# A change to a kernel

A Trainium2 kernel in raw Bass. Each change is traced through the code before it is run; then its result is given, and at the end why.

## The inputs

From the reference program:

~~~python
kernel_name = 'mk_hybrid_d1_jaxref_r8_cb97f6'
~~~

The reference program's inputs, by name, type and shape:

~~~text
L0_attn_a_x: float32 [8, 512, 128]
L0_attn_a_wq: float32 [128, 128]
L0_attn_a_bq: float32 [128]
L0_attn_a_wk: float32 [128, 128]
L0_attn_a_bk: float32 [128]
L0_attn_a_wv: float32 [128, 128]
L0_attn_a_bv: float32 [128]
L0_attn_a_wp: float32 [128, 128]
L0_attn_a_bp: float32 [128]
L0_attn_b_W_attn: float32 [128, 384]
L0_attn_b_b_attn: float32 [384]
L0_attn_b_W_proj: float32 [128, 128]
L0_attn_b_b_proj: float32 [128]
L0_ffn_Wq: float32 [128, 512]
L0_ffn_Wk: float32 [128, 512]
L0_ffn_Ws: float32 [128, 40]
L0_ffn_Wd: float32 [128, 40]
L0_ffn_Wv: float32 [5, 128, 64]
L0_ffn_Wo: float32 [5, 64, 128]
~~~

## The kernel

This version passes the check below. Parts that the changes do not touch are left out, as marked.

~~~python
import numpy as np
import concourse.bass as bass
from concourse import mybir
from contextlib import ExitStack
def attention_and_mixture(nc, x, wa, wp, ba, bv, bp, tab, wqk, wgv, wo, ident_in, mask_in, out):
    F32, BF = mybir.dt.float32, mybir.dt.bfloat16
    ALU, ACT, AX = mybir.AluOpType, mybir.ActivationFunctionType, mybir.AxisListType
    B, T, C = x.shape
    P = 128
    NT = T // P
    ROUNDS = wa.shape[0]
    UNITS = ROUNDS * B
    HEAD, LAST = 3, UNITS + 3
    EPS = 1e-5
    HA, DA = 16, C // 16
    GA = 4
    SA = HA // GA
# ... lines 18 to 23 left out
    HF, DF, E = 8, 64, wo.shape[0] // 64
    GF = 2
    SF = HF // GF
# ... lines 27 to 30 left out
    ZCH = [(0, 128), (128, 256), (256, NX)]
# ... lines 32 to 40 left out
    NA_B = len(BANKS_A1)
    NF_B = GF * NT
    ctx = ExitStack()
    with ctx:
        def sb(name, shape, dt=F32):
            return ctx.enter_context(nc.sbuf_tensor(name, shape, dt))
# ... lines 47 to 52 left out
        class Signal:
            def __init__(self, name, per, unit=1, times=UNITS):
                self.sem = ctx.enter_context(nc.semaphore(name))
                self.per, self.unit, self.times = per, unit, times
                self.first = per * unit
            def at(self, j, n, lag=0):
                value = j * self.first + ((1 - lag) * self.per + n) * self.unit
                return min(max(value, 0), (self.times + 1) * self.first) if isinstance(j, int) else value
        ident = sb("ident", [P, P])
# ... lines 62 to 72 left out
        xnT = sb("xnT", [C, T])
# ... lines 74 to 85 left out
        PT = sb("PT", [P, 2, NA_B, 512])
# ... lines 87 to 94 left out
        stage = sb("stage", [P, 2, PAIRS, T])
        maskf = stage[:, 0, 0, 0:P]
        Qb = sb("Qb", [P, PAIRS, T], BF)
        Kb = sb("Kb", [P, PAIRS, T], BF)
        QF = sb("QF", [DF + 1, HF, T])
# ... lines 100 to 121 stand in the diff
        Y = pb("Y")
# ... lines 123 to 145 stand in the diff
        BEFORE1 = [sum(N_BANKS[i % NS] for i in range(AHEAD, AHEAD + s)) for s in range(NS)]
        m0_filled = Signal("m0_filled", len(M0_USES), times=LAST)
        m0_drained = Signal("m0_drained", len(M0_USES), times=LAST)
# ... lines 149 to 153 left out
        exps_done = Signal("exps_done", N1, times=LAST)
        y_filled = Signal("y_filled", NS, times=LAST)
        y_copied = Signal("y_copied", NS, times=LAST)
        NSET = 6
# ... lines 158 to 164 stand in the diff
        xrF_loaded = Signal("xrF_loaded", 1, 16)
        resA_stored = Signal("resA_stored", 1, 16)
        resF_stored = Signal("resF_stored", 1, 16)
# ... lines 168 to 170 left out
        rowsF_in = Signal("rowsF_in", SF, 16)
# ... lines 172 to 174 left out
        varA_ready = Signal("varA_ready", 1)
        varF_ready = Signal("varF_ready", 1)
        rstdA_ready = Signal("rstdA_ready", 1)
        rstdF_ready = Signal("rstdF_ready", 1)
        xnA_ready = Signal("xnA_ready", 1)
        xnF_ready = Signal("xnF_ready", 1)
        rot_ready = Signal("rot_ready", 2)
        part0_ready = Signal("part0_ready", 2)
        rest1_ready = Signal("rest1_ready", 2)
        part1_ready = Signal("part1_ready", 2)
        part2_ready = Signal("part2_ready", 2)
        nmb_ready = Signal("nmb_ready", SA)
        masked = Signal("masked", SA * NA_B)
        cast_done = Signal("cast_done", 2 * PAIRS)
# ... lines 189 to 195 stand in the diff
        lnF_chain = Signal("lnF_chain", 2)
        outA_chain = Signal("outA_chain", 1)
# ... lines 198 to 205 stand in the diff
            return (m0_filled if use in M0_USES else m1_filled).sem
        def is_free(use):
            return (m0_drained if use in M0_USES else m1_drained).sem
        def filled(k, use, lag=0):
            uses, signal = (M0_USES, m0_filled) if use in M0_USES else (M1_USES, m1_filled)
            return signal.sem, signal.at(k, uses.index(use) + 1, lag)
        def drained(k, use, lag=0):
            uses, signal = (M0_USES, m0_drained) if use in M0_USES else (M1_USES, m1_drained)
            return signal.sem, signal.at(k, uses.index(use) + 1, lag)
        def free_for(k, use, lag=0):
# ... lines 216 to 218 left out
        def parts_of(j):
            return dict(a=0 <= j - 1 < UNITS, f=0 <= j - 2 < UNITS, f_end=0 <= j - 3 < UNITS, a_prep=0 <= j < UNITS,
                        f_prep=0 <= j - 1 < UNITS)
# ... lines 222 to 330 left out
        def _(pe):
# ... lines 332 to 336 left out
            def iteration(j, a, f, f_end, a_prep, f_prep):
# ... lines 338 to 444 left out
                def value_transposes(slot):
# ... lines 446 to 450 left out
                    t = bank(use)
                    for i in range(NT):
                        last = nc.tensor.transpose(t[:, i * P:(i + 1) * P], ySB[:, i * P:(i + 1) * P], ident[:, :])
                    last.then_inc(is_full(use), 1)
                def denominators(slot):
                    g = (slot - 1) % NS - SA
# ... lines 457 to 467 stand in the diff
                    use = f"denT{g}"
                    if not has_values(slot):
                        return skip(use)
                    pe.wait_ge(*drained(j, f"den{g}"))
                    pe.wait_ge(*free_for(j, use))
# ... lines 473 to 479 stand in the diff
                        return skip(use)
                    if use == "A xnT":
                        pe.wait_ge(xnA_ready.sem, xnA_ready.at(j, 1))
                    else:
                        pe.wait_ge(xnF_ready.sem, xnF_ready.at(j, 1, 1))
                    pe.wait_ge(*free_for(j, use))
                    t = bank(use)
                    for i in range(NT):
                        last = nc.tensor.transpose(t[:, i * P:(i + 1) * P], xn[:, i, :], ident[:, :])
                    last.then_inc(is_full(use), 1)
                def a_project(use):
# ... lines 491 to 499 left out
                def a_project_values():
                    if not a_prep:
                        return skip("A v")
                    pe.wait_ge(*free_for(j, "A v"))
                    t = bank("A v")
                    for i in range(NT):
                        last = nc.tensor.matmul(t[:, i * C:(i + 1) * C], xnT[:, i * P:(i + 1) * P], wa_s[:, 4, :],
                                                start=True, stop=True)
                    last.then_inc(is_full("A v"), 1)
# ... lines 509 to 540 left out
                def f_gates(i):
                    use = f"F gate{i}"
                    if not f_prep:
                        return skip(use)
                    pe.wait_ge(*free_for(j, use))
                    t = bank(use)
                    nc.tensor.matmul(t[:, 0:NG + NX], xnT[:, i * P:(i + 1) * P], wgv_s[:, :],
                                     start=True, stop=True).then_inc(is_full(use), 1)
                def z_transposes(c):
# ... lines 550 to 558 left out
                    for i in range(NT):
                        zi = Z[:, i, :, :].rearrange("p e d -> p (e d)")
                        last = nc.tensor.transpose(t[0:hi - lo, i * P:(i + 1) * P], zi[:, lo:hi], ident[:, :])
                    last.then_inc(is_full(use), 1)
                def f_output():
# ... lines 564 to 569 left out
                    for i in range(NT):
                        for c, (lo, hi) in enumerate(ZCH):
                            last = nc.tensor.matmul(t[:, i * C:(i + 1) * C], ZT[0:hi - lo, c, i * P:(i + 1) * P],
                                                    wo_s[0:hi - lo, c, :], start=(c == 0), stop=(c == 2))
                    last.then_inc(is_full("F out"), 1)
                for slot in range(NS):
                    for b in range(STEPS):
                        if b < N_BANKS[slot]:
                            pass2(slot, b)
                        if b < N_BANKS[(slot + AHEAD) % NS]:
                            pass1(slot, b)
# ... lines 581 to 627 stand in the diff
                iteration(j, **ALL)
            for j in range(UNITS, LAST):
                iteration(j, **parts_of(j))
        @block.scalar
        def _(act):
            for s in (exps_done, y_copied, part0_ready, part1_ready, sig_e):
                act.sem_inc(s.sem, s.first)
            act.wait_ge(consts_loaded.sem, 16 * NSET)
            nc.scalar.activation(identb[:, :], ident[:, :], ACT.Copy).then_inc(consts_cast.sem, 1)
            nc.scalar.activation(maskb[:, :], maskf, ACT.Copy).then_inc(consts_cast.sem, 1)
            def iteration(j, a, f, f_end, a_prep, f_prep):
                def drain(use, dst, src):
                    act.wait_ge(*filled(j, use))
                    nc.scalar.activation(dst, src, ACT.Copy).then_inc(is_free(use), 1)
                def exps(slot, b):
# ... lines 643 to 651 stand in the diff
                def rows(group):
                    if not (a_prep if group == 0 else a if group < SA else f):
                        return
                    t = bank(f"rows{group}")
                    if group < SA:
                        act.wait_ge(rowsA_in.sem, rowsA_in.at(j, 2 * group, 1 if group else 0))
                        drain(f"rows{group}", mrowA[:, :], t[:, :].bitcast(BF)[0:2 * GA * NT, 0:P])
# ... lines 659 to 661 left out
                def part0(qk):
                    act.wait_ge(rot_ready.sem, rot_ready.at(j, qk + 1))
                    if qk == 0:
                        act.wait_ge(scattered.sem, scattered.at(j, 0))
                    nc.scalar.activation(parts[:, qk, 0, :], rot, ACT.Copy).then_inc(part0_ready.sem, 1)
                def part1(qk):
                    act.wait_ge(rest1_ready.sem, rest1_ready.at(j, qk + 1))
                    nc.scalar.activation(parts[:, qk, 1, :], rot2, ACT.Copy).then_inc(part1_ready.sem, 1)
                def f_stage(p):
                    if p == 0:
                        act.wait_ge(qf_in.sem, qf_in.at(j, 4, 2))
                    for i, use in enumerate((f"F q{p}", f"F k{p}")):
                        drain(use, stage[:, i, p, :], bank(use)[:, :])
                def f_gates(i):
                    use = f"F gate{i}"
                    if i == 0:
                        act.wait_ge(v_mult.sem, v_mult.at(j, v_mult.per, 2))
                    act.wait_ge(*filled(j, use))
                    nc.scalar.activation(gate[:, i, :, :].rearrange("p g e -> p (g e)"), bank(use)[:, 0:NG], ACT.Copy)
                    nc.scalar.activation(xv[:, i, :], bank(use)[:, NG:NG + NX], ACT.Copy).then_inc(is_free(use), 1)
                for slot in range(NS):
                    for b in range(STEPS):
# ... lines 684 to 729 stand in the diff
                                                 ACT.Exp, scale=-1.0).then_inc(sig_e.sem, 1)
            for j in range(HEAD):
# ... lines 732 to 737 left out
        def _(dve):
            for s in (m0_drained, m1_drained, s1_drained, resA_ready, resF_ready, varA_ready, varF_ready, xnA_ready,
                      xnF_ready, nmb_ready, cast_done, v_mult, z_mult, lnA_chain, lnF_chain, outA_chain, maxA_chain,
                      normA_chain, pick_chain, mix_chain):
                dve.sem_inc(s.sem, s.first)
            nc.vector.memset(Qs[:, :, :], 0.0).then_inc(dve_init.sem, 1)
            nc.vector.memset(Ks[:, :, :], 0.0).then_inc(dve_init.sem, 1)
            nc.vector.memset(Y[:, :], 0.0).then_inc(dve_init.sem, 1)
            nc.vector.memset(Vs[:, :, :, :], 1.0).then_inc(dve_init.sem, 1)
# ... lines 747 to 758 stand in the diff
                    dve.wait_ge(chain.sem, chain.at(j, 1, lag))
                    apart(dve)
                    for i in range(NT):
                        last = nc.vector.bn_aggr(mv[:, i, :], stats[:, i, :])
# ... lines 763 to 768 stand in the diff
                                                       ALU.subtract, ALU.mult)
                    last.then_inc(xn_ready.sem, 1)
                def rotate(qk, half):
                    use = (("A q", "A qp"), ("A k", "A kp"))[qk][half]
# ... lines 773 to 780 left out
                def a_values():
                    dve.wait_ge(y_filled.sem, y_filled.at(j, SA + 1))
                    dve.wait_ge(*filled(j, "A v"))
                    nc.vector.tensor_tensor(
                        Vs[:, :, :, 0:DA], bank("A v")[:, :].rearrange("p (t h d) -> p t h d", t=NT, h=HA),
                        bv_s[:, :].rearrange("p (h d) -> p h d", h=HA).unsqueeze(1).broadcast_to([P, NT, HA, DA]),
                        ALU.add).then_inc(is_free("A v"), 1)
# ... lines 788 to 826 left out
                def a_output():
# ... lines 828 to 833 left out
                    dve.wait_ge(*filled(j, "A out"))
                    flat = res[:, :, :].rearrange("p t c -> p (t c)")
                    nc.vector.tensor_tensor(flat, bank("A out")[:, :], flat, ALU.add).then_inc(resA_ready.sem, 1)
                    dve.wait_ge(resA_ready.sem, resA_ready.at(j, 1, 1))
                    dve.sem_inc(is_free("A out"), 1)
                def f_cast(p):
# ... lines 840 to 913 stand in the diff
                    dve.wait_ge(*filled(j, "F out"))
                    nc.vector.tensor_tensor(res[:, :, :].rearrange("p t c -> p (t c)"), bank("F out")[:, :],
                                            xr[:, :, :].rearrange("p t c -> p (t c)"), ALU.add).then_inc(resF_ready.sem, 1)
                    dve.wait_ge(resF_ready.sem, resF_ready.at(j, 1, 3))
                    dve.sem_inc(is_free("F out"), 1)
                for slot in range(NS):
                    nxt = (slot + 1) % NS
                    if nxt < SA and (a if nxt else a_prep):
                        split_maxima(nxt, 1 if nxt else 0)
                    for b in range(STEPS):
# ... lines 924 to 955 stand in the diff
                iteration(j, **ALL)
            for j in range(UNITS, LAST):
# ... lines 958 to 965 stand in the diff
                def mask(slot, b):
                    pool.wait_ge(exps_done.sem, exps_done.at(j, BEFORE2[slot] + b + 1))
                    apart(pool)
                    for h, kt, col in BANKS_A2[b]:
                        v = PT[:, slot % 2, b, col:col + P]
                        last = nc.gpsimd.affine_select(out=v, in_=v, compare_op=ALU.is_ge, fill=0.0, base=0,
                                                       pattern=[[1, P]], channel_multiplier=-1)
                    last.then_inc(masked.sem, 1)
                def rot_sum(qk):
                    for use in (("A q", "A qp"), ("A k", "A kp"))[qk]:
                        pool.wait_ge(*drained(j, use))
                    nc.gpsimd.tensor_tensor(rot, rot, rot2, ALU.add).then_inc(rot_ready.sem, 1)
                def rest1(qk):
                    pool.wait_ge(part0_ready.sem, part0_ready.at(j, qk + 1))
                    nc.gpsimd.tensor_tensor(rot2, rot, parts[:, qk, 0, :], ALU.subtract).then_inc(rest1_ready.sem, 1)
                def part2(qk):
# ... lines 982 to 1057 stand in the diff
                iteration(j, **ALL)
            for j in range(UNITS, LAST):
                iteration(j, **parts_of(j))
def kernel(L0_attn_a_x, L0_attn_a_wq, L0_attn_a_bq, L0_attn_a_wk, L0_attn_a_bk, L0_attn_a_wv, L0_attn_a_bv, L0_attn_a_wp,
# ... lines 1062 to 1066 left out
    B, T, C = x.shape
# ... lines 1068 to 1089 left out
    E, _, DH = Wv.shape
# ... lines 1091 to 1113 left out
~~~

## The check

Each version is built for the chip and then run in the instruction-level simulator with its race detector on. The run must end, and the outputs must be finite and agree with the reference within bounds. A version can fail by a data race, a semaphore race, a deadlock, NaN or inf, wrong values, a read of memory that it has not written, or a refusal by the build. The simulator fills memory that was never written with NaN and refuses most reads of bytes that still belong to an earlier tile.

## Change 1, to the kernel above

~~~diff
--- before.py
+++ after.py
@@ -100,22 +100,25 @@
         KF = sb("KF", [DF + 1, HF, T])
         gate = sb("gate", [P, NT, 2 * HF, E])
         xv = sb("xv", [P, NT, NX])
-        cmp_ = sb("cmp", [P, NT * 2 * HF, E, E], BF)
         pick = sb("pick", [P, NT, 2 * HF, E])
         wv_s = sb("wv_s", [P, NT, HF, E])
         Vf = sb("Vf", [P, NT, HF, DF])
         nmaxF = sb("nmaxF", [P, HF, NT])
         mrowF = sb("mrowF", [GF * NT, P])
-        ksum = sb("ksum", [P, GF, T])
-        rot, rot2 = ksum[:, 0, :], ksum[:, 1, :]
+        rotated = sb("rotated", [P, 2, T])
+        rot, rot2 = rotated[:, 0, :], rotated[:, 1, :]
+        cmp_ = rotated[:, :, :].rearrange("p a t -> p (a t)").bitcast(BF)[:, 0:NT * 2 * HF * E * E].rearrange(
+            "p (g a b) -> p g a b", a=E, b=E)
         ones = sb("ones", [P, 32])
-        dSB = sb("dSB", [2 * 32, T])
+        dSB = sb("dSB", [P, T])
+        denF = sb("denF", [P, NT, GF])
         recF = sb("recF", [P, NT, GF])
         wz = sb("wz", [P, NT, GF, E])
         Z = sb("Z", [P, NT, E, DF])
-        ztmp = sb("ztmp", [P, NT, E, DF])
-        vtmp = ztmp[:, :, :, :].rearrange("p t e d -> p (t e d)")[:, 0:2 * HF * DF].rearrange(
-            "p (j h d) -> p j h d", j=2, h=HF)
+        ztmp = sb("ztmp", [P, 2, NT, E, DF])
+        VBUF = 4
+        vtmp = ztmp[:, :, :, :, :].rearrange("p b t e d -> p (b t e d)")[:, 0:VBUF * HF * DF].rearrange(
+            "p (j h d) -> p j h d", j=VBUF, h=HF)
         ZT = stage[:, 0, 0:3, :]
         S1 = [pb("S1a"), pb("S1b"), pb("S1c")]
         S2 = [pb("S2a"), pb("S2b")]
@@ -123,23 +126,25 @@
         M0, M1 = pb("M0"), pb("M1")
         M0_USES = ["rows1", "den3", "denT3",
                    "rows2", "ZT0", "ZT2",
-                   "A xnT", "rows3", "A qp",
-                   "A kp", "rows4",
+                   "rows3", "A xnT", "A qp",
+                   "rows4", "A kp",
                    "rows5",
-                   "A yNT", "rows6", "den0", "denT0",
-                   "rows7", "den1", "F xnT", "denT1", "F k0", "F k1",
-                   "F k2", "F k3", "rows0", "den2", "F gate1", "denT2", "F gate3"]
+                   "rows6", "A yNT", "den0", "denT0",
+                   "rows7", "F xnT", "den1", "F k0", "denT1",
+                   "rows0", "F k1", "F k2", "F k3", "F gate1", "den2", "F gate3", "denT2"]
         M1_USES = ["YT7",
                    "ZT1", "F out", "YT0",
                    "A q", "YT1",
                    "A k", "YT2",
                    "YT3",
-                   "A out", "A v", "YT4",
-                   "F q0", "YT5", "F q1",
-                   "F q2", "F q3", "F gate0", "F gate2", "YT6"]
+                   "A v", "A out", "YT4",
+                   "F q0", "YT5",
+                   "F q1", "F q2", "F q3", "F gate0", "F gate2", "YT6"]
         N_BANKS = [NA_B] * SA + [NF_B] * SF
         NS = SA + SF
         STEPS = NA_B
+        V_STEPS = [(s, b) for s, bs in ((2, (0, 1, 2, 3, 4, 7, 8)), (3, (0, 1, 2, 3, 6, 7, 8)), (4, (0, 1, 2, 3, 4, 5)))
+                   for b in bs]
         N1 = sum(N_BANKS)
         AHEAD = 2
         BEFORE2 = [sum(N_BANKS[:s]) for s in range(NS)]
@@ -158,7 +163,7 @@
         consts_loaded = Signal("consts_loaded", NSET, 16)
         x_copied = Signal("x_copied", B, 16)
         consts_cast = Signal("consts_cast", 2)
-        dve_init = Signal("dve_init", 9)
+        dve_init = Signal("dve_init", 8)
         xlA_loaded = Signal("xlA_loaded", 1, 16)
         xlF_loaded = Signal("xlF_loaded", 1, 16)
         xrA_loaded = Signal("xrA_loaded", 3, 16)
@@ -189,7 +194,6 @@
         sig_e = Signal("sig_e", 1)
         v_mult = Signal("v_mult", NT * E)
         v_acc = Signal("v_acc", NT * (E - 1))
-        ksum_done = Signal("ksum_done", GF * SF)
         z_mult = Signal("z_mult", HF)
         z_acc = Signal("z_acc", HF - 1)
         lnA_chain = Signal("lnA_chain", 2)
@@ -198,8 +202,7 @@
         maxA_chain = Signal("maxA_chain", SA)
         normA_chain = Signal("normA_chain", SA)
         pick_chain = Signal("pick_chain", 6)
-        mix_chain = Signal("mix_chain", SF)
-        ksum_chain = Signal("ksum_chain", GF * SF * 2)
+        mix_chain = Signal("mix_chain", 2 * SF)
         def bank(use):
             return M0 if use in M0_USES else M1
         def is_full(use):
@@ -457,11 +460,13 @@
                     use = f"den{g}"
                     if not has_values(slot):
                         return skip(use)
-                    pe.wait_ge(ksum_done.sem, ksum_done.at(j, GF * (g + 1), 3 if slot == 0 else 2))
                     pe.wait_ge(*free_for(j, use))
                     t = bank(use)
-                    for h in range(GF):
-                        last = nc.tensor.matmul(t[32 * h:32 * h + 32, :], ones[:, :], ksum[:, h, :], start=True, stop=True)
+                    for kt in range(NT):
+                        for h in range(GF):
+                            lo = 32 * (2 * h + kt % 2)
+                            last = nc.tensor.matmul(t[lo:lo + 32, :], ones[:, :], PT[:, (SA + g) % 2, NT * h + kt, :],
+                                                    start=(kt < 2), stop=(kt >= 2), tile_position=(0, lo))
                     last.then_inc(is_full(use), 1)
                 def denominator_transposes(slot):
                     g = (slot - 1) % NS - SA
@@ -473,7 +478,7 @@
                     apart(pe)
                     t = bank(use)
                     for i in range(NT):
-                        last = nc.tensor.transpose(t[:, i * P:i * P + 64], dSB[:, i * P:(i + 1) * P], ident[0:64, 0:64])
+                        last = nc.tensor.transpose(t[:, i * P:(i + 1) * P], dSB[:, i * P:(i + 1) * P], ident[:, :])
                     last.then_inc(is_full(use), 1)
                 def xn_transposes(use, has):
                     if not has:
@@ -581,47 +586,46 @@
                         if b % 2 == 1 and b < 2 * NT:
                             values(slot, b // 2)
                         at = (slot, b)
-                        if at == (2, 1):
+                        if b == 2:
+                            rows((slot + 1) % NS)
+                        if at == (2, 3):
                             xn_transposes("A xnT", a_prep)
-                        if at == (3, 1):
+                        if at == (2, 5):
+                            a_project("A q")
+                        if at == (2, 6):
+                            a_project("A qp")
+                        if at == (3, 3):
                             a_project("A k")
-                        if at == (3, 2):
                             a_project("A kp")
-                        if at == (5, 2):
+                        if at == (5, 1):
+                            a_project_values()
+                        if at == (5, 4):
                             a_y_transposes()
-                        if slot == 7 and b in (1, 2):
-                            f_project(b + 1)
-                        if b == 3:
-                            rows((slot + 1) % NS)
-                        if at == (2, 4):
-                            a_project("A q")
-                        if b == 5 and slot in (0, 5, 6, 7):
-                            denominators(slot)
-                        if at == (2, 5):
-                            a_project("A qp")
                         if at == (5, 6):
                             a_output()
-                        if at == (6, 6):
+                        if at == (6, 5):
                             xn_transposes("F xnT", f_prep)
-                        if at == (1, 6):
+                        if at in ((6, 8), (7, 3), (7, 4), (7, 5)):
+                            f_project(((6, 8), (7, 3), (7, 4), (7, 5)).index(at))
+                        if at == (7, 6):
+                            f_gates(0)
+                            f_gates(1)
+                        if b == 7 and slot in (0, 5, 6, 7):
+                            denominators(slot)
+                        if at == (7, 8):
+                            f_gates(2)
+                            f_gates(3)
+                        if at == (1, 5):
                             z_transposes(0)
                             z_transposes(1)
+                        if at == (1, 6):
+                            z_transposes(2)
                         if at == (1, 7):
-                            z_transposes(2)
-                        if at == (1, 8):
                             f_output()
-                        if b == 8 and slot in (0, 5, 6, 7):
-                            denominator_transposes(slot)
-                        if at == (5, 8):
-                            a_project_values()
-                        if at == (6, 8):
-                            f_project(0)
-                        if slot == 7 and b >= 5 and b < 9:
-                            f_gates(b - 5)
                         if b == 9:
                             value_transposes(slot)
-                        if at == (6, 9):
-                            f_project(1)
+                            if slot in (0, 5, 6, 7):
+                                denominator_transposes(slot)
             for j in range(HEAD):
                 iteration(j, **parts_of(j))
             with pe.Fori(HEAD, UNITS) as j:
@@ -643,9 +647,6 @@
                     n = BEFORE2[slot] + b + 1
                     if b == 0:
                         act.wait_ge(y_filled.sem, y_filled.at(j, slot))
-                        if slot in (0, 1, 6, 7):
-                            g = (slot - 2) % NS - SA
-                            act.wait_ge(ksum_done.sem, ksum_done.at(j, GF * (g + 1), 3 if slot < 2 else 2))
                     act.wait_ge(s2_filled.sem, s2_filled.at(j, n))
                     nc.scalar.activation(PT[:, slot % 2, b, :], S2[(n - 1) % len(S2)][:, :], ACT.Exp,
                                          scale=SCALE_A if slot < SA else SCALE_F).then_inc(exps_done.sem, 1)
@@ -684,46 +685,43 @@
                         if b < N_BANKS[slot] and (a if slot < SA else f):
                             exps(slot, b)
                         at = (slot, b)
-                        if at == (2, 1) and a_prep:
+                        if b == 3:
+                            rows((slot + 1) % NS)
+                        if at == (2, 4) and a_prep:
                             act.wait_ge(*filled(j, "A v", 1))
                             act.wait_ge(*filled(j, "F gate3", 1))
                             drain("A xnT", xnT[:, :], bank("A xnT")[:, :])
-                        if at == (5, 3) and a:
+                        if at in ((2, 8), (3, 7)) and a_prep:
+                            part0(slot - 2)
+                        if at in ((3, 0), (3, 9)) and a_prep:
+                            part1(b // 9)
+                        if at == (5, 5) and a:
                             drain("A yNT", yT[:, :], bank("A yNT")[:, :])
-                        if slot == 7 and b in (1, 2) and f_prep:
-                            f_stage(b + 1)
-                        if b == 4:
-                            rows((slot + 1) % NS)
-                        if b == 6 and (f_end if slot == 0 else f if slot > 4 else False):
-                            use = f"den{(slot - 1) % NS - SA}"
-                            drain(use, dSB[:, :], bank(use)[0:64, :])
                         if at == (6, 6) and f_prep:
                             act.wait_ge(*filled(j, "A v"))
                             drain("F xnT", xnT[:, :], bank("F xnT")[:, :])
-                        if slot == 1 and b in (6, 7) and f_end:
-                            for c in ((0, 1), (2,))[b - 6]:
+                        if at in ((6, 8), (7, 3), (7, 4), (7, 5)) and f_prep:
+                            f_stage(((6, 8), (7, 3), (7, 4), (7, 5)).index(at))
+                        if at == (7, 6) and f_prep:
+                            f_gates(0)
+                            f_gates(1)
+                        if b == 8 and (f_end if slot == 0 else f if slot > 4 else False):
+                            use = f"den{(slot - 1) % NS - SA}"
+                            drain(use, dSB[:, :], bank(use)[:, :])
+                        if at == (7, 8) and f_prep:
+                            f_gates(2)
+                            f_gates(3)
+                        if slot == 1 and b in (5, 6) and f_end:
+                            for c in ((0, 1), (2,))[b - 5]:
                                 lo, hi = ZCH[c]
                                 if c == 0:
                                     act.wait_ge(qf_in.sem, qf_in.at(j, 4, 2))
                                 drain(f"ZT{c}", ZT[0:hi - lo, c, :], bank(f"ZT{c}")[0:hi - lo, :])
-                        if at == (2, 8) and a_prep:
-                            part0(0)
-                        if at == (3, 0) and a_prep:
-                            part1(0)
-                        if at == (3, 5) and a_prep:
-                            part0(1)
-                        if at == (3, 8) and a_prep:
-                            part1(1)
                         if b == 8 and (f_end if slot == 0 else a if slot <= SA else f):
                             act.wait_ge(y_filled.sem, y_filled.at(j, slot + 1))
                             nc.scalar.activation(ySB[:, :], Y[:, :], ACT.Copy).then_inc(y_copied.sem, 1)
-                        if at == (6, 8) and f_prep:
-                            f_stage(0)
-                        if slot == 7 and 5 <= b < 9 and f_prep:
-                            f_gates(b - 5)
-                        if at == (6, 9) and f_prep:
-                            f_stage(1)
                         if at == (7, 9) and f_prep:
+                            act.wait_ge(*drained(j, "F gate2"))
                             act.wait_ge(*drained(j, "F gate3"))
                             nc.scalar.activation(wv_s[:, :, :, :].rearrange("p t h e -> p t (h e)"),
                                                  gate[:, :, 0:HF, :].rearrange("p t h e -> p t (h e)"),
@@ -747,12 +745,11 @@
             nc.vector.memset(KF[DF:DF + 1, :, :], 1.0).then_inc(dve_init.sem, 1)
             nc.vector.memset(ones[:, :], 1.0).then_inc(dve_init.sem, 1)
             nc.vector.memset(minus_half[:, :], -0.5).then_inc(dve_init.sem, 1)
-            nc.vector.memset(cmp_[:, :, :, :], 0.0).then_inc(dve_init.sem, 1)
             dve.wait_ge(dve_init.sem, 2)
             nc.vector.memset(Ks[ROWS_P1:ROWS_P2, :, :], 1.0).then_inc(dve_init.sem, 1)
             dve.wait_ge(dve_init.sem, dve_init.per)
             def iteration(j, a, f, f_end, a_prep, f_prep):
-                def normalise(chain, var_ready, rstd_ready, xn_ready, lag):
+                def variances(chain, var_ready, lag):
                     for i in range(NT):
                         last = nc.vector.bn_stats(stats[:, i, :], xl[:, i, :])
                     last.then_inc(chain.sem, 1)
@@ -763,6 +760,7 @@
                     last.then_inc(chain.sem, 1)
                     dve.wait_ge(chain.sem, chain.at(j, 2, lag))
                     nc.vector.tensor_scalar(var_eps[:, :], mv[:, :, 1], EPS, None, ALU.add).then_inc(var_ready.sem, 1)
+                def normalise(rstd_ready, xn_ready, lag):
                     dve.wait_ge(rstd_ready.sem, rstd_ready.at(j, 1, lag))
                     for i in range(NT):
                         last = nc.vector.tensor_scalar(xn[:, i, :], xl[:, i, :], mv[:, i, 0:1], rstd[:, i:i + 1],
@@ -840,74 +838,81 @@
                     for i, dst in enumerate((Qb, Kb)):
                         dve.wait_ge(*drained(j, (f"F q{p}", f"F k{p}")[i]))
                         nc.vector.tensor_copy(dst[:, p, :], stage[:, i, p, :]).then_inc(cast_done.sem, 1)
-                def f_pick():
+                def f_compare():
                     dve.wait_ge(*drained(j, "F gate2", 1))
                     dve.wait_ge(*drained(j, "F gate3", 1))
                     gl = gate[:, :, :, :].rearrange("p t g e -> p (t g) e")
                     n_gl = NT * 2 * HF
                     for e in range(E):
-                        if e:
-                            last = nc.vector.tensor_tensor(cmp_[:, :, 0:e, e], gl[:, :, e:e + 1].broadcast_to([P, n_gl, e]),
-                                                           gl[:, :, 0:e], ALU.is_gt)
+                        last = nc.vector.tensor_tensor(cmp_[:, :, 0:e + 1, e], gl[:, :, e:e + 1].broadcast_to([P, n_gl, e + 1]),
+                                                       gl[:, :, 0:e + 1], ALU.is_gt)
                         if e < E - 1:
                             last = nc.vector.tensor_tensor(cmp_[:, :, e + 1:E, e],
                                                            gl[:, :, e:e + 1].broadcast_to([P, n_gl, E - 1 - e]),
                                                            gl[:, :, e + 1:E], ALU.is_ge)
                     last.then_inc(pick_chain.sem, 1)
+                def f_count():
                     dve.wait_ge(pick_chain.sem, pick_chain.at(j, 1, 2))
                     pk = pick[:, :, :, :].rearrange("p t g e -> p (t g) e")
                     nc.vector.tensor_reduce(pk, cmp_[:, :, :, :], AX.X, ALU.add).then_inc(pick_chain.sem, 1)
+                def f_pick():
                     dve.wait_ge(pick_chain.sem, pick_chain.at(j, 2, 2))
+                    pk = pick[:, :, :, :].rearrange("p t g e -> p (t g) e")
                     nc.vector.tensor_scalar(pk, pk, 1.5, None, ALU.is_lt).then_inc(pick_chain.sem, 1)
-                    dve.wait_ge(sig_e.sem, sig_e.at(j, 1, 2))
+                def f_sigmoid(step):
                     wv2 = wv_s[:, :, :, :].rearrange("p t h e -> p (t h e)")
-                    nc.vector.tensor_scalar(wv2, wv2, 1.0, None, ALU.add).then_inc(pick_chain.sem, 1)
-                    dve.wait_ge(pick_chain.sem, pick_chain.at(j, 4, 2))
-                    nc.vector.reciprocal(wv2, wv2).then_inc(pick_chain.sem, 1)
-                    dve.wait_ge(pick_chain.sem, pick_chain.at(j, 5, 2))
-                    nc.vector.tensor_tensor(wv_s[:, :, :, :].rearrange("p t h e -> p t (h e)"),
-                                            wv_s[:, :, :, :].rearrange("p t h e -> p t (h e)"),
-                                            pick[:, :, 0:HF, :].rearrange("p t h e -> p t (h e)"),
-                                            ALU.mult).then_inc(pick_chain.sem, 1)
-                def f_value_products(i):
-                    if i == 0:
+                    if step == 0:
+                        dve.wait_ge(sig_e.sem, sig_e.at(j, 1, 2))
+                        nc.vector.tensor_scalar(wv2, wv2, 1.0, None, ALU.add).then_inc(pick_chain.sem, 1)
+                    if step == 1:
+                        dve.wait_ge(pick_chain.sem, pick_chain.at(j, 4, 2))
+                        nc.vector.reciprocal(wv2, wv2).then_inc(pick_chain.sem, 1)
+                    if step == 2:
+                        dve.wait_ge(pick_chain.sem, pick_chain.at(j, 5, 2))
+                        nc.vector.tensor_tensor(wv_s[:, :, :, :].rearrange("p t h e -> p t (h e)"),
+                                                wv_s[:, :, :, :].rearrange("p t h e -> p t (h e)"),
+                                                pick[:, :, 0:HF, :].rearrange("p t h e -> p t (h e)"),
+                                                ALU.mult).then_inc(pick_chain.sem, 1)
+                def f_value_product(i, e):
+                    if i == 0 and e == 0:
                         dve.wait_ge(pick_chain.sem, pick_chain.at(j, 6, 2))
                         dve.wait_ge(y_filled.sem, y_filled.at(j, 1))
                         dve.wait_ge(z_acc.sem, z_acc.at(j, HF - 1, 3))
-                    for e in range(E):
-                        n = i * (E - 1) + e
-                        if e and n > 2:
-                            dve.wait_ge(v_acc.sem, v_acc.at(j, n - 2, 2))
-                        nc.vector.tensor_tensor(
-                            vtmp[:, n % 2, :, :] if e else Vf[:, i, :, :],
-                            xv[:, i:i + 1, e * DF:(e + 1) * DF].broadcast_to([P, HF, DF]),
-                            wv_s[:, i, :, e:e + 1].broadcast_to([P, HF, DF]), ALU.mult).then_inc(v_mult.sem, 1)
+                    n = i * (E - 1) + e
+                    if e and n > VBUF:
+                        dve.wait_ge(v_acc.sem, v_acc.at(j, n - VBUF, 2))
+                    nc.vector.tensor_tensor(
+                        vtmp[:, n % VBUF, :, :] if e else Vf[:, i, :, :],
+                        xv[:, i:i + 1, e * DF:(e + 1) * DF].broadcast_to([P, HF, DF]),
+                        wv_s[:, i, :, e:e + 1].broadcast_to([P, HF, DF]), ALU.mult).then_inc(v_mult.sem, 1)
                 def f_mix_weights(slot):
-                    g = (slot - 1) % NS - SA
+                    g, lag = (slot - 1) % NS - SA, 3 if slot == 0 else 2
                     dve.wait_ge(*filled(j, f"denT{g}"))
-                    v = bank(f"denT{g}")[:, :].rearrange("p (t h r) -> p t h r", t=NT, h=4)
-                    nc.vector.reciprocal(recF[:, :, :], v[:, :, 0:GF, 0]).then_inc(is_free(f"denT{g}"), 1)
+                    v = bank(f"denT{g}")[:, :].rearrange("p (t h k r) -> p t h k r", t=NT, h=GF, k=2)
+                    nc.vector.tensor_reduce(denF[:, :, :], v[:, :, :, :, 0], AX.X, ALU.add).then_inc(is_free(f"denT{g}"), 1)
                     dve.wait_ge(*drained(j, f"denT{g}"))
+                    nc.vector.reciprocal(recF[:, :, :], denF[:, :, :]).then_inc(mix_chain.sem, 1)
+                    dve.wait_ge(mix_chain.sem, mix_chain.at(j, 2 * g + 1, lag))
                     nc.vector.tensor_tensor(wz[:, :, :, :], pick[:, :, HF + GF * g:HF + GF * g + GF, :],
                                             recF[:, :, :].unsqueeze(3).broadcast_to([P, NT, GF, E]),
                                             ALU.mult).then_inc(mix_chain.sem, 1)
-                def f_mix(slot):
-                    g, lag = (slot - 1) % NS - SA, 3 if slot == 0 else 2
-                    dve.wait_ge(mix_chain.sem, mix_chain.at(j, g + 1, lag))
-                    dve.wait_ge(*filled(j, f"YT{SA + g}"))
+                def f_mix(g, h, lag):
+                    if h == 0:
+                        dve.wait_ge(mix_chain.sem, mix_chain.at(j, 2 * g + 2, lag))
+                        dve.wait_ge(*filled(j, f"YT{SA + g}"))
                     y = bank(f"YT{SA + g}")[:, :].rearrange("p (t h d) -> p t h d", t=NT, h=GF)
-                    for h in range(GF):
-                        hh = GF * g + h
-                        if hh == 1:
-                            dve.wait_ge(v_acc.sem, v_acc.at(j, v_acc.per, lag))
-                        if hh > 1:
-                            dve.wait_ge(z_acc.sem, z_acc.at(j, hh - 1, lag))
-                        nc.vector.tensor_tensor((ztmp if hh else Z)[:, :, :, :],
-                                                y[:, :, h:h + 1, :].broadcast_to([P, NT, E, DF]),
-                                                wz[:, :, h, :].unsqueeze(3).broadcast_to([P, NT, E, DF]),
-                                                ALU.mult).then_inc(z_mult.sem, 1)
-                    dve.wait_ge(z_mult.sem, z_mult.at(j, GF * g + GF, lag))
-                    dve.sem_inc(is_free(f"YT{SA + g}"), 1)
+                    hh = GF * g + h
+                    if hh == 1:
+                        dve.wait_ge(v_acc.sem, v_acc.at(j, v_acc.per, lag))
+                    if hh > 2:
+                        dve.wait_ge(z_acc.sem, z_acc.at(j, hh - 2, lag))
+                    nc.vector.tensor_tensor(ztmp[:, hh % 2, :, :, :] if hh else Z[:, :, :, :],
+                                            y[:, :, h:h + 1, :].broadcast_to([P, NT, E, DF]),
+                                            wz[:, :, h, :].unsqueeze(3).broadcast_to([P, NT, E, DF]),
+                                            ALU.mult).then_inc(z_mult.sem, 1)
+                    if h == GF - 1:
+                        dve.wait_ge(z_mult.sem, z_mult.at(j, GF * g + GF, lag))
+                        dve.sem_inc(is_free(f"YT{SA + g}"), 1)
                 def f_output():
                     dve.wait_ge(xrF_loaded.sem, xrF_loaded.at(j, 1, 3))
                     dve.wait_ge(resA_stored.sem, resA_stored.at(j, 1, 2))
@@ -924,32 +929,46 @@
                         if b < N_BANKS[(slot + AHEAD) % NS] and (a if slot < 2 else f if slot < 6 else a_prep):
                             maxima(slot, b)
                         at = (slot, b)
-                        if at == (1, 1) and f:
-                            f_pick()
-                        if at == (1, 5) and a_prep:
+                        if b == 1 and slot in (0, 1, 6, 7) and (f if slot > 1 else f_end):
+                            f_mix((slot - 2) % NS - SA, 1, 3 if slot < 2 else 2)
+                        if at == (1, 6) and a_prep:
                             dve.wait_ge(xlA_loaded.sem, xlA_loaded.at(j, 1))
-                            normalise(lnA_chain, varA_ready, rstdA_ready, xnA_ready, 0)
-                        if at == (1, 8) and f_end:
-                            f_output()
-                        if at in ((1, 9), (2, 3), (2, 9), (3, 5)) and f:
-                            f_value_products(((1, 9), (2, 3), (2, 9), (3, 5)).index(at))
-                        if a_prep and at in ((2, 4), (2, 5), (3, 1), (3, 2)):
-                            rotate(*divmod(((2, 4), (2, 5), (3, 1), (3, 2)).index(at), 2))
+                            variances(lnA_chain, varA_ready, 0)
+                        if at == (1, 8) and a_prep:
+                            normalise(rstdA_ready, xnA_ready, 0)
+                        if at in ((2, 5), (2, 6), (3, 4), (3, 5)) and a_prep:
+                            rotate(*divmod(((2, 5), (2, 6), (3, 4), (3, 5)).index(at), 2))
+                        if at == (5, 2) and a_prep:
+                            a_values()
                         if at == (5, 7) and a:
                             a_output()
-                        if at == (5, 8) and a_prep:
-                            a_values()
+                        if at == (0, 3) and f:
+                            f_compare()
+                        if at == (1, 2) and f:
+                            f_count()
+                        if at == (1, 3) and f:
+                            f_pick()
+                            f_sigmoid(0)
+                        if at == (1, 4) and f:
+                            f_sigmoid(1)
+                        if at == (1, 5) and f:
+                            f_sigmoid(2)
+                        if at in V_STEPS and f:
+                            f_value_product(*divmod(V_STEPS.index(at), E))
+                        if at == (1, 7) and f_end:
+                            f_output()
+                        if at == (6, 2) and f_prep:
+                            dve.wait_ge(xlF_loaded.sem, xlF_loaded.at(j, 1, 1))
+                            variances(lnF_chain, varF_ready, 1)
                         if at == (6, 4) and f_prep:
-                            dve.wait_ge(xlF_loaded.sem, xlF_loaded.at(j, 1, 1))
-                            normalise(lnF_chain, varF_ready, rstdF_ready, xnF_ready, 1)
-                        if slot == 7 and 4 <= b < 8 and f_prep:
-                            f_cast(b - 4)
-                        if b == 8 and slot in (0, 5, 6, 7) and (f if slot else f_end):
-                            f_mix_weights(slot)
-                        if b == 9 and slot in (0, 5, 6, 7) and (f if slot else f_end):
-                            f_mix(slot)
+                            normalise(rstdF_ready, xnF_ready, 1)
+                        if at in ((7, 2), (7, 5), (7, 6), (7, 7)) and f_prep:
+                            f_cast(((7, 2), (7, 5), (7, 6), (7, 7)).index(at))
                         if b == 9 and 1 <= slot <= SA and a:
                             a_norm(slot - 1)
+                        if b == 9 and slot in (0, 5, 6, 7) and (f if slot else f_end):
+                            f_mix_weights(slot)
+                            f_mix((slot - 1) % NS - SA, 0, 2 if slot else 3)
             for j in range(HEAD):
                 iteration(j, **parts_of(j))
             with dve.Fori(HEAD, UNITS) as j:
@@ -958,8 +977,7 @@
                 iteration(j, **parts_of(j))
         @block.gpsimd
         def _(pool):
-            for s in (rstdA_ready, rstdF_ready, rot_ready, rest1_ready, part2_ready, masked, v_acc, ksum_done, z_acc,
-                      ksum_chain):
+            for s in (rstdA_ready, rstdF_ready, rot_ready, rest1_ready, part2_ready, masked, v_acc, z_acc):
                 pool.sem_inc(s.sem, s.first)
             pool.wait_ge(dve_init.sem, dve_init.per)
             def iteration(j, a, f, f_end, a_prep, f_prep):
@@ -982,76 +1000,46 @@
                     pool.wait_ge(part1_ready.sem, part1_ready.at(j, qk + 1))
                     nc.gpsimd.tensor_tensor(parts[:, qk, 2, :], rot2, parts[:, qk, 1, :],
                                             ALU.subtract).then_inc(part2_ready.sem, 1)
-                def f_value_sums(i):
-                    for e in range(1, E):
-                        n = i * (E - 1) + e
-                        pool.wait_ge(v_mult.sem, v_mult.at(j, i * E + e + 1, 2))
-                        if n > 1:
-                            pool.wait_ge(v_acc.sem, v_acc.at(j, n - 1, 2))
-                        nc.gpsimd.tensor_tensor(Vf[:, i, :, :], Vf[:, i, :, :], vtmp[:, n % 2, :, :],
-                                                ALU.add).then_inc(v_acc.sem, 1)
-                def key_sums(slot, h):
-                    g = slot - SA
-                    pool.wait_ge(exps_done.sem, exps_done.at(j, BEFORE2[slot] + NT * (h + 1)))
-                    if g:
-                        pool.wait_ge(*filled(j, f"den{g - 1}"))
-                    else:
-                        pool.wait_ge(*filled(j, "den3"))
-                    pt = PT[:, slot % 2, NT * h:NT * h + NT, :]
-                    for i in (1, 2, 3):
-                        ins = nc.gpsimd.tensor_tensor(ksum[:, h, :], pt[:, 0, :] if i == 1 else ksum[:, h, :],
-                                                      pt[:, i, :], ALU.add)
-                        if i < 3:
-                            ins.then_inc(ksum_chain.sem, 1)
-                            pool.wait_ge(ksum_chain.sem, ksum_chain.at(j, 2 * (GF * g + h) + i, 2))
-                        else:
-                            ins.then_inc(ksum_done.sem, 1)
-                def f_mix(slot):
-                    g, lag = (slot - 1) % NS - SA, 3 if slot in (0, 7) else 2
-                    for h in range(GF):
-                        hh = GF * g + h
-                        if hh:
-                            pool.wait_ge(z_mult.sem, z_mult.at(j, hh + 1, lag))
-                            if hh > 1:
-                                pool.wait_ge(z_acc.sem, z_acc.at(j, hh - 1, lag))
-                            nc.gpsimd.tensor_tensor(Z[:, :, :, :], Z[:, :, :, :], ztmp[:, :, :, :],
-                                                    ALU.add).then_inc(z_acc.sem, 1)
+                def f_value_sum(i, e):
+                    if e == 0:
+                        return
+                    n = i * (E - 1) + e
+                    pool.wait_ge(v_mult.sem, v_mult.at(j, i * E + e + 1, 2))
+                    if n > 1:
+                        pool.wait_ge(v_acc.sem, v_acc.at(j, n - 1, 2))
+                    nc.gpsimd.tensor_tensor(Vf[:, i, :, :], Vf[:, i, :, :], vtmp[:, n % VBUF, :, :],
+                                            ALU.add).then_inc(v_acc.sem, 1)
+                def f_mix(g, h, lag):
+                    hh = GF * g + h
+                    if hh:
+                        pool.wait_ge(z_mult.sem, z_mult.at(j, hh + 1, lag))
+                        if hh > 1:
+                            pool.wait_ge(z_acc.sem, z_acc.at(j, hh - 1, lag))
+                        nc.gpsimd.tensor_tensor(Z[:, :, :, :], Z[:, :, :, :], ztmp[:, hh % 2, :, :, :],
+                                                ALU.add).then_inc(z_acc.sem, 1)
                 for slot in range(NS):
                     for b in range(STEPS):
                         if slot < SA and a:
                             mask(slot, b)
                         at = (slot, b)
-                        if at == (1, 1) and f_end:
-                            f_mix(0)
-                        if at == (1, 5) and a_prep:
+                        if b in (0, 2) and slot in (0, 1, 6, 7) and (f if slot > 1 else f_end):
+                            f_mix((slot - 2) % NS - SA, b // 2, 3 if slot < 2 else 2)
+                        if at == (1, 6) and a_prep:
                             pool.wait_ge(varA_ready.sem, varA_ready.at(j, 1))
                             nc.gpsimd.tensor_tensor(rstd[:, :], var_eps[:, :], minus_half[:, :],
                                                     ALU.pow).then_inc(rstdA_ready.sem, 1)
-                        if at in ((1, 9), (2, 3), (2, 9), (3, 5)) and f:
-                            f_value_sums(((1, 9), (2, 3), (2, 9), (3, 5)).index(at))
-                        if a_prep:
-                            if at == (2, 6):
-                                rot_sum(0)
-                            if at == (2, 9):
-                                rest1(0)
-                            if at == (3, 1):
-                                part2(0)
-                            if at == (3, 3):
-                                rot_sum(1)
-                            if at == (3, 6):
-                                rest1(1)
-                            if at == (3, 9):
-                                part2(1)
-                        if f and slot in (6, 7) and b == 1:
-                            f_mix(slot - 1)
-                        if at == (6, 4) and f_prep:
+                        if at in ((2, 6), (3, 5)) and a_prep:
+                            rot_sum(slot - 2)
+                        if at in ((2, 8), (3, 7)) and a_prep:
+                            rest1(slot - 2)
+                        if at in ((3, 0), (3, 9)) and a_prep:
+                            part2(b // 9)
+                        if at in V_STEPS and f:
+                            f_value_sum(*divmod(V_STEPS.index(at), E))
+                        if at == (6, 2) and f_prep:
                             pool.wait_ge(varF_ready.sem, varF_ready.at(j, 1, 1))
                             nc.gpsimd.tensor_tensor(rstd[:, :], var_eps[:, :], minus_half[:, :],
                                                     ALU.pow).then_inc(rstdF_ready.sem, 1)
-                        if slot >= SA and f and b in (5, 8):
-                            key_sums(slot, (b - 5) // 3)
-                        if at == (0, 1) and f_end:
-                            f_mix(7)
             for j in range(HEAD):
                 iteration(j, **parts_of(j))
             with pool.Fori(HEAD, UNITS) as j:
~~~

### Trace

1. The diff, hunk by hunk.
- SBUF: the separate `cmp_` buffer is gone and becomes a BF view of the new `rotated`, which replaces `ksum`. `dSB` grows from 64 to 128 partitions, `denF` is new, `ztmp` gets two buffers, and `vtmp` gets `VBUF = 4`.
- `M0_USES` and `M1_USES` are reordered; `V_STEPS` is new.
- `dve_init` goes 9 to 8, `ksum_done` and `ksum_chain` go, and `mix_chain` becomes `2 * SF`.
- PE: `den{g}` reads PT directly into four quadrants with `tile_position`; `denT` transposes 128 partitions; the slot schedule is rewritten.
- ACT: the `ksum_done` wait before `exps` is removed and the schedule is rewritten.
- DVE: the `cmp_` memset is removed; normalise, pick, value products and mix are split and moved.
- Pool: `key_sums` is removed; value sums and mix are split.

2. Sizes. `ZCH` ends in a chunk starting at 256, and `V_STEPS` has 7+7+6 = 20 entries = `NT * E`, so with NT=4, E=5. `cmp_` needs 4*16*25 = 1600 BF elements; `rotated` gives 2*512 fp32 = 2048 BF elements, so it fits. `ztmp` adds 4*5*64*4 = 5120 bytes and the old `cmp` returns 3200, a growth near 2 KiB. The full SBUF total cannot be formed from the printed lines.

3. Is the diagonal of `cmp_` unwritten without the memset? The loop writes `cmp_[:, :, 0:e + 1, e]`, so at e=0 it writes element (0,0), and at e=4 elements 0..4. `is_gt` of a value with itself gives 0. Every element is written before `f_count`.

4. Does `cmp_` collide with `rot`? Compare is at (0,3) and count at (1,2); `rotate` starts at (2,5) on the same DVE. The other direction needs pool's `part2(1)` at (3,9) to finish before the next compare. The waits through the scatter and pass 1 are in left-out lines, so this stays open but is not used.

5. The denominators. For g=0, h=0 the values of lo are 0, 32, 0, 32; for h=1 they are 64, 96, 64, 96. `start=(kt < 2)` opens each quadrant once and kt 2, 3 accumulate. The Trainium skill's PSUM page says the cleared region is the bank by the quadrants written, so the four groups do not clear each other. All 128 rows of `dSB` are filled. The transposed column is 32*(2h+k)+r, matching `(t h k r)`; the reduce over k gives [P, NT, GF].

6. The removed `ksum_done` wait in `exps`: can exps(6,0) overwrite PT buffer 0 while den0 reads it? den0 is issued at (5,7); ACT at (5,8) runs `drain(use, dSB...)`, which waits for den0 filled, before it reaches slot 6. Slots 0 and 7 work alike. That wait closes it.

7. Chains. Pick: compare 1, count 2, pick 3, sigmoid 4, 5, 6; the waits 1, 2, 4, 5, 6 fit. Mix: for g=0 the reciprocal makes 1 and the product 2; for g=3 they make 7 and 8, and `per` is 8. `vtmp`: n=5 reuses buffer 1 and waits for `v_acc` 1; n=16 reuses buffer 0 and waits for 12. `ztmp`: hh=3 waits for `z_acc` 1, hh=7 for 5.

8. Does the PE issue order match the lists? M1: YT7 (0,9), ZT1 (1,5), F out (1,7), YT0, A q (2,5), YT1, A k (3,3), YT2, YT3, A v (5,1), A out (5,6), YT4, F q0 (6,8), YT5 (6,9), F q1..q3 (7,3..5), gates 0 and 2, YT6. M0 around slot 6: rows7 (6,2), F xnT (6,5), den1 (6,7), F k0 (6,8), denT1 (6,9). Then rows0, k1..k3, gate1, den2 (7,7), gate3 (7,8), denT2 (7,9). Both match the lists.

9. Each M0 use must also be drained before the next one fills. What does ACT do at slot 6, b=8? Its lines stand in this order:
- `if at in ((6, 8), (7, 3), (7, 4), (7, 5)) and f_prep:` runs `f_stage(0)`.
- Later, `if b == 8 and (f_end if slot == 0 else f if slot > 4 else False):` runs the drain of den1 into `dSB`.
`f_stage(0)` drains "F q0", then "F k0", and `drain` begins with `act.wait_ge(*filled(j, use))`. So ACT waits for F k0 filled before it has drained den1.

10. Can F k0 be filled without den1 drained? Both live in M0, with den1 directly before F k0 in `M0_USES`. PE issues den1 at (6,7) and `f_project(0)` at (6,8). The printed producers all wait on `free_for(j, use)`, the guard for the preceding use of the bank. The bodies of `free_for` and `f_project` are left out, but the in-order counting of `m0_drained` gives this guard its only sensible meaning: the preceding use's drain. The only drain of den1 is the ACT line that comes after `f_stage(0)`.

11. The numbers: rows7 is index 16 of M0 counting from 0, F xnT 17, den1 18, F k0 19. ACT waits for the filled count of this iteration to reach 20. PE, before producing it, waits for the drained count to reach 19. The drained count stays at 18 because its 19th increment sits behind ACT's wait. Neither engine can move; F q0 in M1 is filled and drained first and does not help.

12. Is it reached? It needs `f` and `f_prep` in one iteration. At j=2, `f` is 0 <= 0 and `f_prep` is 0 <= 1 < UNITS, both true for the several units here. At j=1, `f` is false and den1 is skipped, so the cycle first closes in the third head iteration, before the Fori.

13. Does slot 7 show the same fault? ACT at (7,8) drains den2 first, and `f_gates(2)` and `f_gates(3)` follow, so gate3 can be filled. At (7,6) gate1 precedes den2 in M0. Only (6,8) has the wrong order.

14. Ranking: the PE–ACT cycle at (6,8) is met on every schedule, as queue order is fixed on both engines. The open `rot` question of step 4 is only possible and lies behind hidden waits. The forecast is a deadlock in which PE waits for den1 drained and ACT waits for F k0 filled.

Verdict before the run: it deadlocks (chance of passing: 4 in 100).

### Result

The version deadlocked.

~~~text
DeadlockException: Deadlock detected!
simulate(): machine quiescent with 24 timeline(s) still parked — deadlock:
  core 0 I-1976: parked on SemWait { wait: SyncWait { sync_type: semaphore, id: 105, ant_name: Some("m0_drained"), wait_mode: sem_ge_imm, wait_value: Some(106), wait_reg: None }, receive_overhead_ns: 29 }
  core 0 I-251: parked on SemWait { wait: SyncWait { sync_type: semaphore, id: 105, ant_name: Some("m0_drained"), wait_mode: sem_ge_imm, wait_value: Some(109), wait_reg: None }, receive_overhead_ns: 0 }
  core 0 I-4948: parked on SemWait { wait: SyncWait { sync_type: semaphore, id: 104, ant_name: Some("m0_filled"), wait_mode: sem_ge_imm, wait_value: Some(107), wait_reg: None }, receive_overhead_ns: 8 }
[cut]
~~~

## Trying a fix

Steps 9 to 11 found this. M0_USES has 29 entries, so at j=2 counts start at 87: m0_drained 106 is PE awaiting den1, m0_filled 107 is ACT awaiting F k0. The waiter for 109 (rows0 drained) likely stands in left-out lines. The message is cut.

~~~diff
--- before.py
+++ after.py
@@ -701,6 +701,4 @@
                             act.wait_ge(*filled(j, "A v"))
                             drain("F xnT", xnT[:, :], bank("F xnT")[:, :])
-                        if at in ((6, 8), (7, 3), (7, 4), (7, 5)) and f_prep:
-                            f_stage(((6, 8), (7, 3), (7, 4), (7, 5)).index(at))
                         if at == (7, 6) and f_prep:
                             f_gates(0)
@@ -709,4 +707,6 @@
                             use = f"den{(slot - 1) % NS - SA}"
                             drain(use, dSB[:, :], bank(use)[:, :])
+                        if at in ((6, 8), (7, 3), (7, 4), (7, 5)) and f_prep:
+                            f_stage(((6, 8), (7, 3), (7, 4), (7, 5)).index(at))
                         if at == (7, 8) and f_prep:
                             f_gates(2)
~~~

At (6, 8) ACT now drains den1 before f_stage(0), so PE can fill F k0 and then denT1. The stages at (7, 3) to (7, 5) keep their places relative to other ACT work. No count or buffer changes. The remaining risk is a fault hidden until now: the reuse of rotated by cmp_, or a left-out DMA wait that disagrees with the new bank order. The printed schedules otherwise agree, so a pass is more likely than not. Chance of passing: 83 in 100.

The patched version passed the check.

The pass confirms that the order inside ScalarE's step (6, 8) was the fault. It does not confirm the try's guess about the left-out waiter for 109, and nothing was run on a chip. The patch cures the fault and adds no semaphore wait. ScalarE's F q0 drain now stands behind den1's drain, a small loss of freedom; the new schedule, buffers and denominators stay.

## Why change 1 failed

The rule, from the code, is that an engine which drains several uses of a bank must drain them in the order of the bank's list, because the next use is filled only after the drain of the one before it.

Before the change ScalarE drained den1 at b == 6 and reached `f_stage(0)` only at (6, 8), so the order of statements inside that step did not matter. The change moved the drain to b == 8, into the same step and below `f_stage(0)`.

A chip would hang too: the cycle lies in the semaphores and in each engine's instruction order, and the Trainium skill's page on debugging hangs names unsatisfiable semaphore waits as a cause.

The trace in hindsight. The forecast was right. Steps 9 to 11 decided it.

Step 10 rested on the left-out bodies of `free_for` and `f_project`; the printed wait on `m0_drained` bears the guard out. Step 12 assumed several units, as `UNITS` has no printed value; the numbers fit j=2. Step 4 left the next compare against `part2(1)` open. The deadlock does not turn on it, and the patched version keeps those lines and passed the check with its race detector on.

To carry over. When a change reorders a shared PSUM bank's uses or moves drains between steps, compare each draining engine's order, across steps and within a single step, against the bank's use list, not only the producer's order.
